# A change to a kernel

A Trainium2 kernel in raw Bass. Each change is traced through the code before it is run; then its result is given, and at the end why.

## The inputs

From the reference program:

~~~python
kernel_name = 'mk_cond_seq_d1_seqx_r4_0b3fc7'
_drawn_inputs = setup_inputs
def setup_inputs(seed: int=0):
    np.random.seed(seed)
    _w = jnp.asarray
    def _rec_inputs():
        import jax
        import jax.numpy as jnp
        _rk = jax.random.key(seed)
        x = -0.0003929 + 0.9999 * jax.random.normal(jax.random.fold_in(_rk, 1), (128, 64, 256), jnp.float32)
        _lenS = 64 - jax.random.randint(jax.random.fold_in(_rk, 7), (128,), 0, max(1, 64 // 4) + 1, jnp.int32)
        _lenS2 = 64 - jax.random.randint(jax.random.fold_in(_rk, 8), (128,), 0, max(1, 64 // 4) + 1, jnp.int32)
        cond_256 = -0.0209273 + 1.04763 * jax.random.normal(jax.random.fold_in(_rk, 11), (128, 64), jnp.float32)
        return (x, cond_256)
    x, cond_256 = _rec_inputs()
    def _L0_cond_setup():
        import jax, jax.numpy as jnp
        import numpy as np
        EPS = 1e-06
        def act_quant(x):
            scale = 127.0 / jnp.clip(jnp.max(jnp.abs(x), axis=-1, keepdims=True), 1e-05, None)
            return jnp.clip(jnp.round(x * scale), -128.0, 127.0) / scale
        def weight_quant(w):
            scale = 1.0 / jnp.clip(jnp.mean(jnp.abs(w)), 1e-05, None)
            return jnp.clip(jnp.round(w * scale), -1.0, 1.0) / scale
        key = jax.random.key(seed)
        k0, k1, k2, k3, k4 = jax.random.split(key, 5)
        B, S, D, FF, C = (4, 1024, 256, 1024, 64)
        return {'x': jax.random.normal(k0, (B, S, D), jnp.float32), 'cond': jax.random.normal(k1, (B, C), jnp.float32), 'norm_w': jax.random.normal(k2, (D, C), jnp.float32) * 0.02, 'up_w': jax.random.normal(k3, (2 * FF, D), jnp.float32) * 0.02, 'down_w': jax.random.normal(k4, (D, FF), jnp.float32) * 0.02}
    _L0_cond_all = _L0_cond_setup()
    _L0_cond_in = {k: v for k, v in _L0_cond_all.items() if k in ('norm_w', 'up_w', 'down_w')}
    del _L0_cond_all
    return {'x': x, 'cond_256': cond_256, 'L0_cond_norm_w': _L0_cond_in['norm_w'], 'L0_cond_up_w': _L0_cond_in['up_w'], 'L0_cond_down_w': _L0_cond_in['down_w']}
def setup_inputs(seed=0):
    import zlib
    import numpy as np
    out = dict(_drawn_inputs(seed))
    spreads = {}
    factors = {'cond_256': 8.0, 'L0_cond_norm_w': 8.0}
    for name, (base, spread) in spreads.items():
        noise = np.random.default_rng([zlib.crc32(name.encode()), seed]).standard_normal(out[name].shape)
        drawn = base * np.exp(spread * noise) if base else spread * noise
        out[name] = jnp.asarray(drawn.astype(out[name].dtype))
    for name, factor in factors.items():
        out[name] = (out[name] * factor).astype(out[name].dtype)
    return out
~~~

## The kernel

This version passes the check below. Parts that the changes do not touch are left out, as marked.

~~~python
import concourse.bass as bass
from concourse import mybir
from contextlib import ExitStack
def cond_bitlinear_ffn(nc: bass.Bass, x, cond_norm, up_wT, down_wT, out):
    fp32, fp16, bf16 = mybir.dt.float32, mybir.dt.float16, mybir.dt.bfloat16
    int16, int32 = mybir.dt.int16, mybir.dt.int32
    ALU, ACT, AX = mybir.AluOpType, mybir.ActivationFunctionType, mybir.AxisListType
    P = 128
    B, S, D = x.shape
    C = cond_norm.shape[0]
    FF = down_wT.shape[0]
    KD = D // P
    NF = FF // P
    NG = 4
    TOK = NG * P
    NT = B * S // TOK
    G = NT * NG
    BT = TOK // S
    SP_B = P // BT
    CW = 512
    NJ = FF // CW
    VAL, GATE = 0, 1
    AHEAD = 2
    F32G = 2
    XS, HS, QS, US, HA = 6, 3, 6, 3, 4
    DEQ = 16
    W0, W1 = 12, 62
    NP = (W1 - W0) // 2
    NPH = NJ * NP
    AS_HERE = (2, W1 - 2)
    A22, A11, A12 = 0, 1, 2
    S1, S2, S3, S4 = 0, 1, 2, 3
    EPS = 1e-6
    QMIN = 1e-5
    TINY = 1e-30
    TOP, H_ROOM = 2.0 ** 10, 2.0 ** -2
    EXP_BITS = 0x7F800000
    GRID = 2.0 ** -24
    x_tiles = x.rearrange("b s d -> (b s) d").rearrange("(t p n) d -> t p (n d)", p=P, n=NG)
    out_tiles = out.rearrange("b s d -> (b s) d").rearrange("(t p n) d -> t p (n d)", p=P, n=NG)
    def quantised(g):
        if g < 8:
            return max(0, g - 2)
        return min(G, g - 1 if g < W1 else g)
    def downed(g):
        behind = 5 if g < 10 else 4 if g < W1 else 3 if g < G else 0
        return max(0, min(G, g - behind))
    def paired(g):
        return W0 <= g < W1
    def hcount(g):
        return g + 1 - F32G if g < W0 else W0 - F32G + g - W1 + 1
    def hgroup(i):
        return i + F32G if i < W0 - F32G else W1 + i - (W0 - F32G)
    def unit(g, j):
        return NJ * g + j if g < W0 else NJ * W0 + NJ * (g - W1) + j
    def before(u):
        return u - US + 1
    def last_early(place):
        last = NJ * W0 - 1
        return last - (last - place) % US + 1
    scale_dram = nc.dram_tensor("scale_dram", [B, D], fp32).ap()
    ctx = ExitStack()
    with ctx:
        def sb(name, shape, dt):
            return ctx.enter_context(nc.sbuf_tensor(name, shape, dt))
        def pb(name, shape, dt=fp32):
            return ctx.enter_context(nc.psum_tensor(name, shape, dt))
        def sem(name):
            return ctx.enter_context(nc.semaphore(name))
        ident = sb("ident", [P, P], fp32)
        ident_16 = sb("ident_16", [P, P], fp16)
        ones = sb("ones", [P, P], fp32)
        half_neg = sb("half_neg", [P, NG], fp32)
# ... lines 74 to 89 left out
        comp = sb("comp", [P, NJ, 2], fp32)
# ... lines 91 to 122 left out
        val_b = sb("val_b", [P, NJ, CW], fp32)
        hT = sb("hT", [P, HS, 2, KD, P], fp16)
        gel = sb("gel", [P, US + 1, CW], fp32)
        act_h = sb("act_h", [P, HA, NJ, CW], fp32)
        tmax = sb("tmax", [P, 2], fp32)
        tmax_last = sb("tmax_last", [P, 4], fp32)
        tclip = sb("tclip", [P, 2], fp32)
        trec = sb("trec", [P, 2], fp32)
        deq = sb("deq", [P, DEQ], fp32)
        q_grid = sb("q_grid", [P, 2, FF], fp16)
        q_last = sb("q_last", [P, FF], fp16)
        qT = sb("qT", [P, QS, NF, P], fp16)
        qT_last = sb("qT_last", [P, NF, P], fp16)
        y_out = sb("y_out", [P, 2, NG, D], fp32)
        ps_gate = [pb(f"ps_gate{i}", [P, CW]) for i in range(US)]
        ps_val = [pb(f"ps_val{i}", [P, CW]) for i in range(US)]
        ps_y = [pb(f"ps_y{i}", [P, CW]) for i in range(2)]
        ps_grow = [ps_gate[0], ps_gate[1]]
        ps_cross = [ps_val[0], ps_val[1]]
        ps_first = [ps_gate[2], ps_val[2]]
        u_last = unit(G - 1, NJ - 1)
        last_bank = {G - 3: ps_val[unit(G - 1, 0) % US], G - 2: ps_gate[unit(G - 1, 1) % US]}
        def y_bank(g):
            return last_bank.get(g, ps_y[g % 2])
        ps_awake, ps_scaleT, ps_rep = ps_gate[2], ps_val[2], ps_val[2]
        ps_xT, ps_nat, ps_chain = ps_y[0], ps_y[1], ps_y[1]
        cond_loaded = sem("cond_loaded")
        w_loaded = [[sem(f"w_loaded{j}{s}") for s in range(2)] for j in range(NJ)]
        dw_loaded = sem("dw_loaded")
        x_first = [sem(f"x_first{i}") for i in range(F32G)]
        x_loaded = [sem(f"x_loaded{i}") for i in range(XS)]
# ... lines 154 to 168 left out
        wt_ready = sem("wt_ready")
# ... lines 170 to 184 left out
        h_a_ready = sem("h_a_ready")
# ... lines 186 to 218 left out
        last_qT = [sem(f"last_qT{j}") for j in range(NJ)]
# ... lines 220 to 234 left out
        gate_ready = sem("gate_ready")
        val_ready = sem("val_ready")
# ... lines 237 to 239 left out
        def _(sp):
            def load_w(j, s):
                sp.dma_start(w_in[:, j, s, :, :], up_wT[:, j, s, :, :]).then_inc(w_loaded[j][s], 16)
            def load_x(t):
                if t >= XS:
                    sp.wait_ge(y_summed, NG * (t - XS + 1))
                sp.dma_start(x_sb[:, t % XS, :, :].rearrange("p n d -> p (n d)"), x_tiles[t, :, :])\
                    .then_inc(x_loaded[t % XS], 16)
# ... lines 248 to 258 left out
            def turn_h(g):
                i = hcount(g) - 1
                sp.wait_ge(lo_ready, hcount(g))
                if i >= HS:
                    sp.wait_ge(val_ready, unit(hgroup(i - HS), NJ - 1) + 1)
                sp.dma_start_transpose(out=hT[:, i % HS, :, :, :].rearrange("p s k t -> p (s k) t"),
                                       in_=h_hl[:, g % 2, :, :].rearrange("p s d -> p (s d)"))\
# ... lines 266 to 280 left out
            def turn_q(g):
                sp.wait_ge(q_ready, g + 1)
                if g >= QS:
                    sp.wait_ge(y_ready, g - QS + 1)
                sp.dma_start_transpose(out=qT[:, g % QS, :, :], in_=q_grid[:, g % 2, :])\
                    .then_inc(qT_loaded[g % QS], 16)
            def store(t):
                sp.wait_ge(y_summed, NG * (t + 1))
                sp.dma_start(out_tiles[t, :, :], y_out[:, t % 2, :, :].rearrange("p n d -> p (n d)"))\
                    .then_inc(y_stored[t % 2], 16)
# ... lines 291 to 316 left out
            def turn_quantised(g):
                for i in range(quantised(g - 1), min(quantised(g), G - 1)):
                    turn_q(i)
# ... lines 320 to 356 left out
        def _(pool):
            def rms_of(t, lo=0, hi=NG):
                i = t + 1 if t or lo else 0
                pool.wait_ge(msq_ready, i + 1)
                nc.gpsimd.tensor_tensor(msq_eps[:, t % 2, lo:hi], msq[:, t % 2, lo:hi], eps[:, lo:hi], ALU.add)\
                    .then_inc(rms_step, 1)
                pool.wait_ge(rms_step, i + 1)
                if t == 2:
                    pool.wait_ge(rms_s_ready, 1)
                    pool.wait_ge(h_ready, NJ * F32G)
                nc.gpsimd.tensor_tensor(rms[:, t % 2, lo:hi], msq_eps[:, t % 2, lo:hi], half_neg[:, lo:hi], ALU.pow)\
                    .then_inc(rms_ready, 1)
                if t:
                    scale_rms(t)
# ... lines 371 to 383 left out
            def low_part(g):
                pool.wait_ge(hi_ready, hcount(g))
                nc.gpsimd.tensor_tensor(h_hl[:, g % 2, 1, :], h[:, g % 2, :], h_hl[:, g % 2, 0, :], ALU.subtract)\
                    .then_inc(lo_ready, 1)
# ... lines 388 to 399 left out
            def own_low(i):
                pool.wait_ge(own_hi, i + 1)
                nc.gpsimd.tensor_tensor(own_hl[:, i % 2, 1, :, :], own[:, i % 2, 1:4, :], own_hl[:, i % 2, 0, :, :],
                                        ALU.subtract).then_inc(own_lo, 1)
            def sums_low(i):
                pool.wait_ge(sums_hi, i + 1)
                nc.gpsimd.tensor_tensor(sums_hl[:, i % 2, 1, :, :], sums[:, i % 2, :, :], sums_hl[:, i % 2, 0, :, :],
                                        ALU.subtract).then_inc(sums_lo, 1)
            def h_b(p):
                g, j = W0 + 2 * (p // NJ) + 1, p % NJ
                pool.wait_ge(val_b_ready, p + 1)
                pool.wait_ge(gelu_b_ready, p + 1)
                pool.wait_ge(q_ready, g - HA + 1)
                nc.gpsimd.tensor_tensor(act_h[:, g % HA, j, :], val_b[:, p % 2, :], gel[:, 2 + p % 2, :], ALU.mult)\
                    .then_inc(h_b_ready, 1)
            def weight_sums(j):
                pool.wait_ge(wlo_ready, 2 * j + 2)
                pool.wait_ge(whi_ready, 2 * j + 2)
                pool.wait_ge(val_ready, NJ * F32G)
                for s in (GATE, VAL):
                    pool.wait_ge(w_loaded[j][s], 16)
                (g0, g1), (v0, v1) = [[w_in[:, j, s, k, :] for k in range(KD)] for s in (GATE, VAL)]
                nc.gpsimd.tensor_tensor(g0, v0, g0, ALU.subtract).then_inc(wt_sum, 1)
                pool.wait_ge(wt_sum, 4 * j + 1)
                nc.gpsimd.tensor_tensor(v0, v1, v0, ALU.subtract).then_inc(wt_sum, 1)
                pool.wait_ge(wt_sum, 4 * j + 2)
                nc.gpsimd.tensor_tensor(v1, v1, g0, ALU.subtract).then_inc(wt_sum, 1)
                pool.wait_ge(wt_sum, 4 * j + 3)
                nc.gpsimd.tensor_tensor(g1, g1, v1, ALU.subtract).then_inc(wt_sum, 1)
# ... lines 429 to 443 left out
            def next_rms(g):
                if g % NG == 1 and g // NG + 1 < NT:
                    rms_of(g // NG + 1)
            for g in range(F32G, W0):
                if g + AHEAD < W0:
                    low_part(g + AHEAD)
                else:
                    pair_sums(g + AHEAD - W0)
                    own_low(g + AHEAD - W0)
                    sums_low(g + AHEAD - W0)
                next_rms(g)
                if g in (3, 4):
                    weight_sums(g - 3)
            rms_of(W0 // NG + 1)
            for p in range(NPH):
                i, g = p // NJ, W0 + p
                if p % NJ == 0:
                    if p:
                        h_b(p - 1)
                    if i + 2 < NP:
                        pair_sums(i + 2)
                    elif i + 2 == NP:
                        low_part(W1)
                        low_part(W1 + 1)
                else:
                    if i + 2 < NP:
# ... lines 470 to 474 left out
                    h_b(p - 1)
            h_b(NPH - 1)
            for g in range(W1, G - AHEAD):
                low_part(g + AHEAD)
        @block.scalar
        def _(act):
# ... lines 481 to 489 left out
            def high_part(g):
                i = hcount(g) - 1
                act.wait_ge(hmul_ready, hcount(g))
                if i >= 2:
                    act.wait_ge(hT_loaded[(i - 2) % HS], 16 * ((i - 2) // HS + 1))
                nc.scalar.copy(h_hl[:, g % 2, 0, :], h[:, g % 2, :]).then_inc(hi_ready, 1)
            def w_high(j):
                act.wait_ge(recip_ready, 1 + j)
                for s in (GATE, VAL):
                    col = 1 + 2 * j + (s if j == 0 else 0)
                    nc.scalar.activation(w_hi[:, j, s, :, :], w_in[:, j, s, :, :], ACT.Copy,
                                         scale=recip[:, col:col + 1]).then_inc(whi_ready, 1)
            def gelu(g, j):
                u = unit(g, j)
                if g < F32G:
                    act.wait_ge(rms_ready, 1)
                    scale = rms[:, 0, g:g + 1]
                else:
                    scale = comp[:, j, GATE:GATE + 1]
                if g == F32G:
                    act.wait_ge(comp_ready, j + 1)
                if NJ * W0 <= u < NJ * W0 + US:
                    if u % US == 2:
                        act.wait_ge(h_b_ready, NPH - 1)
                    else:
                        act.wait_ge(h_a_ready, NPH - 1 + u % US)
                elif u >= US:
                    act.wait_ge(h_ready, before(u))
                act.wait_ge(gate_ready, u + 1)
                nc.scalar.activation(gel[:, u % US, :], ps_gate[u % US][:, :], ACT.Gelu, scale=scale)\
                    .then_inc(gelu_ready, 1)
            def own_high(i):
                act.wait_ge(pair_mul, 2 * i + 2)
                if i >= 2:
                    act.wait_ge(own_loaded[i % 2], 16 * (i // 2))
                nc.scalar.copy(own_hl[:, i % 2, 0, :, :], own[:, i % 2, 1:4, :]).then_inc(own_hi, 1)
            def sums_high(i):
                act.wait_ge(pair_sum, 4 * i + 4)
                if i >= 2:
                    act.wait_ge(sums_loaded[i % 2], 16 * (i // 2))
                nc.scalar.copy(sums_hl[:, i % 2, 0, :, :], sums[:, i % 2, :, :]).then_inc(sums_hi, 1)
# ... lines 531 to 539 left out
            def copy_cross(p):
                act.wait_ge(cross_ready, p + 1)
                if p >= 2:
                    act.wait_ge(val_b_ready, p - 1)
                nc.scalar.copy(cross[:, p % 2, :], ps_cross[p % 2][:, :]).then_inc(cross_copied, 1)
            def gelu_a(p):
                act.wait_ge(h_a_ready if p >= 2 else h_ready, p - 1 if p >= 2 else last_early(p % 2))
                act.wait_ge(gate_a_ready, p + 1)
                nc.scalar.activation(gel[:, p % 2, :], ps_first[p % 2][:, :], ACT.Gelu, scale=comp[:, 1, GATE:GATE + 1])\
                    .then_inc(gelu_a_ready, 1)
            def gelu_b(p):
# ... lines 551 to 554 left out
                act.wait_ge(gate_b_ready, p + 1)
                nc.scalar.activation(gel[:, 2 + p % 2, :], ps_grow[p % 2][:, :], ACT.Gelu, scale=comp[:, 1, GATE:GATE + 1])\
                    .then_inc(gelu_b_ready, 1)
            def quantise_here(g):
                if g == AS_HERE[0]:
                    act.wait_ge(q_ready, g)
                act.wait_ge(qT_loaded[(g - 2) % QS], 16 * ((g - 2) // QS + 1))
                act.wait_ge(trec_ready, g + 1)
                nc.scalar.activation(q_grid[:, g % 2, :], act_h[:, g % HA, :, :].rearrange("p j c -> p (j c)"), ACT.Copy,
                                     scale=trec[:, g % 2:g % 2 + 1]).then_inc(q_ready, 1)
            def weight_sum_high(j, s):
                act.wait_ge(wt_sum, 4 * (j + 1))
                act.wait_ge(recip_ready, 2)
                nc.scalar.activation(wt_hi[:, j, s, :, :], w_in[:, j, s, :, :], ACT.Copy, scale=recip[:, 3:4])\
                    .then_inc(wt_hi_ready, 1)
            def last_take():
                act.wait_ge(last_turned[0], 1)
                nc.scalar.copy(qT_last[:, 0:NF // NJ, :].rearrange("p f t -> p (f t)").bitcast(int16),
                               ps_gate[(u_last + 1) % US][:, :].bitcast(int16)[:, 0:CW]).then_inc(last_qT[0], 1)
            for n in range(F32G):
                nc.scalar.dma_start(x_sb[:, 0, n, :], x_tiles[0, :, n * D:(n + 1) * D]).then_inc(x_first[n], 16)
            act.wait_ge(const_ready, 1)
            nc.scalar.activation(table[:, :], half_neg[:, 0:1], ACT.Gelu).then_inc(table_ready, 1)
            square(0, 0)
            square(0, 1).then_inc(msq_ready, 1)
            square(0, 2)
            square(0, 3).then_inc(msq_ready, 1)
            gelu(0, 0)
# ... lines 583 to 592 left out
            def squares(t, n):
                if 2 <= t < NT:
                    square(t, n)
                    ins = square(t, n + 1)
                    if n == 2:
                        ins.then_inc(msq_ready, 1)
            for g in range(F32G, W0):
# ... lines 600 to 603 left out
                    own_high(g + AHEAD - W0)
                if g == 3:
                    act.wait_ge(dw_loaded, 16)
                    nc.scalar.activation(dw_abs[:, :, :], dw[:, :, :], ACT.Abs, accum_out=dsum[:, :])\
                        .then_inc(dsum_ready, 1)
                if g == 5:
                    act.wait_ge(drec_ready, 1)
                    nc.scalar.activation(dw_int[:, :, :], dw[:, :, :], ACT.Copy, scale=drec[:, 0:1])\
                        .then_inc(dwint_ready, 1)
                if g == 4:
                    weight_sum_high(0, GATE)
                    weight_sum_high(0, VAL)
                if g in (6, 7):
                    weight_sum_high(1, (GATE, VAL)[g - 6])
                if g % NG < 2:
                    squares(g // NG + 1, 2 * (g % NG))
                elif g + 2 >= W0:
                    squares(W0 // NG + 1, 2 * (g + 2 - W0))
                    sums_high(g + 2 - W0)
                gelu(g, 0)
                for i in range(max(AS_HERE[0], quantised(g - 1)), quantised(g)):
                    quantise_here(i)
            gelu(W0 - 1, 1)
            def one_square(t, n):
                if t < NT:
                    ins = square(t, n)
                    if n == NG - 1:
                        ins.then_inc(msq_ready, 1)
            for p in range(NPH):
                i, g = p // NJ, W0 + p
                copy_one(p)
# ... lines 635 to 664 left out
        def _(dve):
            count = [0]
            def chain(ins):
                count[0] += 1
                ins.then_inc(setup_step, 1)
                dve.wait_ge(setup_step, count[0])
            def power_of_two(i, lo, hi):
                n = hi - lo
                dve.wait_ge(row_ready, i + 1)
# ... lines 674 to 677 left out
                nc.vector.tensor_scalar(top_diag[0:n, i, 0:n], ident[0:n, 0:n], top_pow[0:n, i:i + 1], None, ALU.mult)\
                    .then_inc(top_ready, 1)
            def take_power(i, lo, hi):
                dve.wait_ge(spread_ready, i + 1)
                nc.vector.reciprocal(recip[:, lo:hi], ps_chain[:, P:P + hi - lo]).then_inc(recip_ready, 1)
                chain(nc.vector.tensor_copy(power[:, lo:hi], ps_chain[:, P:P + hi - lo]))
            def weight_comp(j):
                lo = 1 + 2 * j
                both = power[:, lo:lo + 2] if j == 0 else power[:, lo:lo + 1].broadcast_to([P, 2])
                nc.vector.tensor_scalar(comp[:, j, :], both, power[:, 0:1], 1.0 / H_ROOM, ALU.mult, ALU.mult)\
                    .then_inc(comp_ready, 1)
            def joint_weights():
                nc.vector.tensor_scalar(ratio[:, :], power[:, 1:3], recip[:, 3:4], None, ALU.mult).then_inc(ratio_ready, 1)
                nc.vector.tensor_scalar(least[:, :], recip[:, 3:4], recip[:, 0:1], H_ROOM * QMIN / (127.0 * GRID),
                                        ALU.mult, ALU.mult).then_inc(ratio_ready, 1)
                dve.wait_ge(ratio_ready, 2)
                dve.wait_ge(whi_ready, 2)
                for part, to in ((w_hi, wj_hi), (w_lo, wj_lo)):
                    nc.vector.tensor_scalar(to[:, 0:2, :], part[:, 0, GATE, :, :], ratio[:, GATE:GATE + 1], None, ALU.mult)\
                        .then_inc(wj_ready, 1)
                    nc.vector.tensor_scalar(to[:, 2, :], part[:, 0, VAL, 1, :], ratio[:, VAL:VAL + 1], None, ALU.mult)\
                        .then_inc(wj_ready, 1)
            def weight_sum_low(j, s):
                dve.wait_ge(wt_hi_ready, 2 * j + (1 if s == GATE else 2))
                nc.vector.scalar_tensor_tensor(wt_lo[:, j, s, :, :], w_in[:, j, s, :, :], recip[:, 3:4],
                                               wt_hi[:, j, s, :, :], ALU.mult, ALU.subtract).then_inc(wt_ready, 1)
            def first_scale():
                dve.wait_ge(scaleT_summed, 1)
                nc.vector.tensor_scalar(scaleT[:, :, :].rearrange("p k b -> p (k b)"), ps_scaleT[:, 0:KD * BT], 1.0, None,
                                        ALU.add).then_inc(scaleT_ready, 1)
                dve.wait_ge(scaleT_ready, 1)
            def take_xT(g):
                dve.wait_ge(xT_turned, g + 1)
                nc.vector.tensor_tensor(hT32[:, g, :, :].rearrange("p k (b s) -> p (k b) s", s=SP_B),
                                        ps_xT[:, 0:D].rearrange("p (c s) -> p c s", s=SP_B),
                                        scaleT[:, :, :].rearrange("p k b -> p (k b)").unsqueeze(2)
                                        .broadcast_to([P, KD * BT, SP_B]), ALU.mult).then_inc(hT32_ready, 1)
            def scale_max():
                dve.wait_ge(nat_summed, 1)
                nc.vector.tensor_scalar(scale_nat[:, :], ps_nat[:, 0:D], 1.0, None, ALU.add).then_inc(scale_ready, 1)
                dve.wait_ge(scale_ready, 1)
                nc.vector.tensor_reduce(maxima[:, 0:1], scale_nat[:, :], AX.X, ALU.max, apply_absolute_value=True)\
                    .then_inc(wmax_ready, 1)
            def scale_first_tile():
                dve.wait_ge(rep_summed, 1)
                nc.vector.tensor_scalar(scale_tok[:, 0, :], ps_rep[:, 0:D], 1.0, None, ALU.add)\
                    .then_inc(scale0_ready, 1)
# ... lines 725 to 732 left out
            def weight_low(j, s):
                col = 1 + 2 * j + (s if j == 0 else 0)
                dve.wait_ge(whi_ready, 2 * j + (1 if s == GATE else 2))
                nc.vector.scalar_tensor_tensor(w_lo[:, j, s, :, :], w_in[:, j, s, :, :], recip[:, col:col + 1],
                                               w_hi[:, j, s, :, :], ALU.mult, ALU.subtract).then_inc(wlo_ready, 1)
            def scale_rms():
                dve.wait_ge(rms_ready, 2)
                nc.vector.tensor_scalar(rms_s[:, 0, :], rms[:, 0, :], recip[:, 0:1], H_ROOM, ALU.mult, ALU.mult)\
                    .then_inc(rms_s_ready, 1)
            def scale_h(g):
                t, n = g // NG, g % NG
                if n == 0 or g == F32G:
                    dve.wait_ge(rms_s_ready, t + 1)
                    dve.wait_ge(x_loaded[t % XS], 16 * (t // XS + 1))
                    if t == 0:
                        dve.wait_ge(scale0_ready, 1)
                    else:
                        dve.wait_ge(scale_loaded[t % 2], 16 * ((t + 1) // 2 if t % 2 else t // 2))
                if paired(g):
                    i, m = divmod(g - W0, 2)
                    if i >= 2:
                        dve.wait_ge(own_lo, i - 1)
                        dve.wait_ge(pair_sum, 4 * (i - 1))
                    at = KD * (1 - m)
                    nc.vector.scalar_tensor_tensor(own[:, i % 2, at:at + KD, :].rearrange("p k c -> p (k c)"),
                                                   x_sb[:, t % XS, n, :], rms_s[:, t % 2, n:n + 1], scale_tok[:, t % 2, :],
                                                   ALU.mult, ALU.mult).then_inc(pair_mul, 1)
                    return
                if hcount(g) > 2:
                    dve.wait_ge(lo_ready, hcount(g) - 2)
                nc.vector.scalar_tensor_tensor(h[:, g % 2, :], x_sb[:, t % XS, n, :], rms_s[:, t % 2, n:n + 1],
                                               scale_tok[:, t % 2, :], ALU.mult, ALU.mult).then_inc(hmul_ready, 1)
            def combine(g, j):
                u = unit(g, j)
                if g < F32G:
                    dve.wait_ge(rms_ready, 1)
                    scale = rms[:, 0, g:g + 1]
                else:
                    scale = comp[:, j, VAL:VAL + 1]
                if g == F32G:
                    dve.wait_ge(comp_ready, j + 1)
                if g - HA >= AS_HERE[0]:
                    dve.wait_ge(q_ready, g - HA + 1)
                dve.wait_ge(gelu_ready, u + 1)
                dve.wait_ge(val_ready, u + 1)
                nc.vector.scalar_tensor_tensor(act_h[:, g % HA, j, :], ps_val[u % US][:, :], scale, gel[:, u % US, :],
                                               ALU.mult, ALU.mult).then_inc(h_ready, 1)
            def u2_cross(p):
                dve.wait_ge(cross_copied, p + 1)
                dve.wait_ge(u2_ready, p + 1)
                nc.vector.tensor_tensor(ps_cross[p % 2][:, :], ps_grow[p % 2][:, :], cross[:, p % 2, :], ALU.add)\
                    .then_inc(u2_crossed, 1)
            def u3_cross(p):
                dve.wait_ge(u3_ready, p + 1)
                if p >= 2:
                    dve.wait_ge(h_b_ready, p - 1)
                nc.vector.tensor_tensor(val_b[:, p % 2, :], ps_grow[p % 2][:, :], cross[:, p % 2, :], ALU.add)\
                    .then_inc(val_b_ready, 1)
            def h_a(p):
                g, j = W0 + 2 * (p // NJ), p % NJ
                dve.wait_ge(q_ready, g - HA + 1)
                dve.wait_ge(gelu_a_ready, p + 1)
                dve.wait_ge(val_a_ready, p + 1)
                nc.vector.tensor_tensor(act_h[:, g % HA, j, :], ps_cross[p % 2][:, :], gel[:, p % 2, :], ALU.mult)\
                    .then_inc(h_a_ready, 1)
            def token_scale(g):
                i = g % 2
                if paired(g):
                    dve.wait_ge((h_a_ready, h_b_ready)[(g - W0) % 2], NJ * ((g - W0) // 2 + 1))
                else:
                    dve.wait_ge(h_ready, unit(g, NJ - 1) + 1)
                nc.vector.tensor_reduce(tmax[:, i:i + 1], act_h[:, g % HA, :, :], AX.XY, ALU.max,
                                        apply_absolute_value=True).then_inc(tmax_ready, 1)
                dve.wait_ge(tmax_ready, g + 1)
                low = least[:, 0:1] if paired(g) else QMIN / (127.0 * GRID)
                nc.vector.tensor_scalar(tclip[:, i:i + 1], tmax[:, i:i + 1], 1.0 / (127.0 * GRID), low, ALU.mult, ALU.max)\
                    .then_inc(tclip_ready, 1)
                if AS_HERE[0] <= g - 2 < AS_HERE[1]:
                    dve.wait_ge(q_ready, g - 1)
                dve.wait_ge(tclip_ready, g + 1)
                nc.vector.reciprocal(trec[:, i:i + 1], tclip[:, i:i + 1]).then_inc(trec_ready, 1)
            def dequant_scale(g):
                if g >= DEQ:
                    dve.wait_ge(y_summed, g - DEQ + 1)
                n = 2 if g == G - 1 else 1 if paired(g) else 0
                nc.vector.tensor_scalar(deq[:, g % DEQ:g % DEQ + 1], tclip[:, g % 2:g % 2 + 1], dunit[:, n:n + 1], None,
                                        ALU.mult).then_inc(deq_ready, 1)
            def quantise(g):
                i = g % 2
# ... lines 822 to 826 left out
                nc.vector.tensor_scalar(q_grid[:, i, :], act_h[:, g % HA, :, :].rearrange("p j c -> p (j c)"),
                                        trec[:, i:i + 1], None, ALU.mult).then_inc(q_ready, 1)
            def quantise_last():
                g = G - 1
                dve.wait_ge(trec_ready, g + 1)
                for j in range(NJ):
                    nc.vector.tensor_scalar(q_last[:, j * CW:(j + 1) * CW], act_h[:, g % HA, j, :], trec[:, g % 2:g % 2 + 1],
                                            127.0 * GRID, ALU.mult, ALU.mult).then_inc(q_half, 1)
            def sum_y(g):
                t, n = g // NG, g % NG
                if n == 0 and t >= 2:
                    dve.wait_ge(y_stored[t % 2], 16 * (t // 2))
                dve.wait_ge(deq_ready, g + 1)
                dve.wait_ge(y_ready, g + 1)
                nc.vector.scalar_tensor_tensor(y_out[:, t % 2, n, :], y_bank(g)[:, 0:D], deq[:, g % DEQ:g % DEQ + 1],
                                               x_sb[:, t % XS, n, :], ALU.mult, ALU.add).then_inc(y_summed, 1)
            def sum_downed(g):
                for i in range(downed(g - 2), min(downed(g - 1), G - 1)):
                    sum_y(i)
            def last_part(lo, hi, i):
                u = unit(G - 1, NJ - 1)
                dve.wait_ge(gelu_ready, u + 1)
                dve.wait_ge(last_half, i + 1)
                nc.vector.scalar_tensor_tensor(act_h[:, (G - 1) % HA, NJ - 1, lo:hi], ps_val[(u + i) % US][:, 0:hi - lo],
                                               comp[:, NJ - 1, VAL:VAL + 1], gel[:, u % US, lo:hi], ALU.mult, ALU.mult)\
                    .then_inc(last_h, 1)
                dve.wait_ge(last_h, i + 1)
                nc.vector.tensor_reduce(tmax_last[:, 1 + i:2 + i], act_h[:, (G - 1) % HA, NJ - 1, lo:hi], AX.X, ALU.max,
                                        apply_absolute_value=True).then_inc(last_max, 1)
            def last_group():
                g, i = G - 1, (G - 1) % 2
                dve.wait_ge(ident16_ready, 1)
                dve.wait_ge(h_ready, unit(G - 1, 0) + 1)
                nc.vector.tensor_reduce(tmax_last[:, 0:1], act_h[:, g % HA, 0, :], AX.X, ALU.max,
                                        apply_absolute_value=True).then_inc(last_max, 1)
                last_part(0, CW // 2, 0)
                last_part(CW // 2, CW, 1)
                dve.wait_ge(last_max, 3)
                nc.vector.tensor_reduce(tclip[:, i:i + 1], tmax_last[:, :], AX.X, ALU.max).then_inc(tclip_ready, 1)
                dve.wait_ge(tclip_ready, g + 1)
                nc.vector.reciprocal(trec[:, i:i + 1], tclip[:, i:i + 1]).then_inc(trec_ready, 1)
                quantise_last()
                dequant_scale(g)
                sum_y(g - 4)
                dve.wait_ge(last_turned[1], 1)
                nc.vector.tensor_copy(qT_last[:, NF // NJ:NF, :].rearrange("p f t -> p (f t)").bitcast(int16),
                                      ps_gate[(u_last + 2) % US][:, :].bitcast(int16)[:, 0:CW]).then_inc(last_qT[1], 1)
                sum_y(g - 3)
                sum_y(g - 2)
                sum_y(g - 1)
                dve.wait_ge(deq_ready, g + 1)
                dve.wait_ge(y_ready, g + 1)
                nc.vector.scalar_tensor_tensor(y_out[:, (NT - 1) % 2, NG - 1, :], ps_y[g % 2][:, 0:D],
                                               deq[:, g % DEQ:g % DEQ + 1], x_sb[:, (NT - 1) % XS, NG - 1, :],
                                               ALU.mult, ALU.add).then_inc(last_y, 1)
            def down_weight_mean():
                dve.wait_ge(dtotal_ready, 1)
                chain(nc.vector.tensor_scalar(dmean[:, :], ps_y[1][:, 0:1], 1.0 / (D * FF), QMIN, ALU.mult, ALU.max))
                nc.vector.reciprocal(drec[:, :], dmean[:, :]).then_inc(drec_ready, 1)
                nc.vector.tensor_copy(dunit[:, 0:1], dmean[:, :])
                nc.vector.tensor_scalar(dunit[:, 1:2], dmean[:, :], comp[:, 1, GATE:GATE + 1], None, ALU.mult)
                chain(nc.vector.tensor_scalar(dunit[:, 2:3], dmean[:, :], 1.0 / (127.0 * GRID), None, ALU.mult))
            def ternary_down_weights():
                dve.wait_ge(dwint_ready, 1)
                nc.vector.tensor_scalar(dw_q[:, :, :], dw_int[:, :, :], 1.0, -1.0, ALU.min, ALU.max)\
                    .then_inc(dw_ready, 1)
# ... lines 893 to 930 left out
            for g in range(F32G, W0):
# ... lines 932 to 941 left out
                sum_downed(g)
                combine(g, 0)
                if g == 5:
                    ternary_down_weights()
                    weight_sum_low(0, GATE)
                if g == 6:
                    weight_sum_low(0, VAL)
                if g == 7:
                    joint_weights()
                if g in (9, 10):
                    weight_sum_low(1, (GATE, VAL)[g - 9])
            combine(W0 - 1, 1)
            for p in range(NPH):
                i, g = p // NJ, W0 + p
                if p:
                    h_a(p - 1)
                for n in range(quantised(g - 1), quantised(g)):
                    token_scale(n)
                    dequant_scale(n)
                u2_cross(p)
                sum_downed(g)
                if p % NJ == 0:
                    if i + 2 < NP:
                        scale_h(g + 4)
                        scale_h(g + 5)
                    elif i + 2 == NP:
                        scale_h(W1)
                        scale_h(W1 + 1)
                u3_cross(p)
            h_a(NPH - 1)
            for g in range(W1, G):
                if g + AHEAD < G:
                    scale_h(g + AHEAD)
                if g > W1:
                    combine(g - 1, 1)
                sum_downed(g)
# ... lines 978 to 981 left out
        def _(pe):
            def keep_awake(n):
                for _ in range(n):
                    nc.tensor.transpose(ps_awake[:, 0:P], ident[:, :], ident[:, :])
            def first_scale():
                for k in range(KD):
                    ins = nc.tensor.matmul(ps_scaleT[:, k * BT:(k + 1) * BT], norm_sb[:, k * P:(k + 1) * P],
                                           cond_sb[:, 0:BT], start=True, stop=True)
                ins.then_inc(scaleT_summed, 1)
            def turn_x(g):
# ... lines 992 to 996 left out
                ins.then_inc(xT_turned, 1)
            def rows(i, lo, hi, ready):
                pe.wait_ge(wmax_ready, ready)
                if i >= 1:
                    pe.wait_ge(recip_ready, i)
                nc.tensor.transpose(ps_chain[0:hi - lo, 0:P], maxima[:, lo:hi], ident[:, :]).then_inc(row_ready, 1)
            def spread(i, lo, hi):
                pe.wait_ge(top_ready, i + 1)
                n = hi - lo
                nc.tensor.matmul(ps_chain[:, P:P + n], ones[0:n, :], top_diag[0:n, i, 0:n], start=True, stop=True)\
                    .then_inc(spread_ready, 1)
            def project_f32(bank, g, j, s):
                for k in range(KD):
                    ins = nc.tensor.matmul(bank[:, :], hT32[:, g, k, :], w_in[:, j, s, k, :], start=(k == 0),
                                           stop=(k == KD - 1))
                return ins
            def project(bank, g, j, s):
                parts = hT[:, (hcount(g) - 1) % HS, :, :, :]
                for k in range(KD):
# ... lines 1016 to 1022 left out
                return ins
            def product(bank, left, right, start):
                (left_hi, left_lo), (hi, lo) = left, right
                nc.tensor.matmul(bank[:, :], left_hi, hi, start=start, stop=False, skip_group_check=not start)
                nc.tensor.matmul(bank[:, :], left_hi, lo, start=False, stop=False, skip_group_check=not start)
                return nc.tensor.matmul(bank[:, :], left_lo, hi, start=False, stop=True, skip_group_check=not start)
            def block(p, b):
                return [ownT[:, p // NJ % 2, part, b, :] for part in range(2)]
            def block_sum(p, b):
                return [sumsT[:, p // NJ % 2, part, b, :] for part in range(2)]
            def weight(p, s, k):
                if p % NJ == 1:
                    return w_hi[:, 1, s, k, :], w_lo[:, 1, s, k, :]
                n = k if s == GATE else 2
                return wj_hi[:, n, :], wj_lo[:, n, :]
            def weight_sum(p, s, k):
                return wt_hi[:, p % NJ, s, k, :], wt_lo[:, p % NJ, s, k, :]
            def product_four(p):
                pe.wait_ge(val_b_ready, p + 1)
                product(ps_grow[p % 2], block(p, A22), weight_sum(p, GATE, 1), False).then_inc(gate_b_ready, 1)
            def phase(p):
                i, g = p // NJ, W0 + p
                grow, over, one = ps_grow[p % 2], ps_cross[p % 2], ps_first[p % 2]
                if p % NJ == 0:
                    pe.wait_ge(own_loaded[i % 2], 16 * (i // 2 + 1))
                if p == 0:
                    pe.wait_ge(wj_ready, 4)
                    pe.wait_ge(wt_ready, 4)
                if p < 2:
                    pe.wait_ge(gelu_ready, last_early(p))
                else:
                    pe.wait_ge(gelu_b_ready, p - 1)
                product(grow, block(p, A11), weight(p, GATE, 0), True).then_inc(one_ready, 1)
                if p % NJ == 0:
                    pe.wait_ge(sums_loaded[i % 2], 16 * (i // 2 + 1))
                if p < 2:
                    pe.wait_ge(h_ready, last_early(p))
                else:
                    pe.wait_ge(h_a_ready, p - 1)
                product(over, block_sum(p, S1), weight_sum(p, GATE, 0), True).then_inc(cross_ready, 1)
                if p:
                    product_four(p - 1)
                pe.wait_ge(one_copied, p + 1)
                product(grow, block_sum(p, S2), weight_sum(p, VAL, 1), False).then_inc(u2_ready, 1)
                product(one, block(p, A12), weight(p, GATE, 1), False).then_inc(gate_a_ready, 1)
                downs(g)
                pe.wait_ge(u2_crossed, p + 1)
                product(grow, block_sum(p, S3), weight_sum(p, VAL, 0), False).then_inc(u3_ready, 1)
                product(over, block_sum(p, S4), weight(p, VAL, 1), False).then_inc(val_a_ready, 1)
            def half(g, j, s):
                u = unit(g, j)
                if NJ * W0 <= u < NJ * W0 + US:
                    n = u % US
                    if s == GATE:
                        pe.wait_ge(*((gelu_b_ready, NPH - 1 + n) if n < 2 else (gelu_a_ready, NPH - 1)))
                    else:
                        pe.wait_ge(*((h_a_ready, NPH - 1 + n) if n < 2 else (gelu_a_ready, NPH)))
                elif u >= US:
                    pe.wait_ge(gelu_ready if s == GATE else h_ready, before(u))
                if g < F32G:
                    if g == 0:
                        pe.wait_ge(w_loaded[j][s], 16)
                    if j == 0 and s == GATE:
                        pe.wait_ge(hT32_ready, g + 1)
                else:
                    if g == F32G:
                        pe.wait_ge(whi_ready, 2 * j + (1 if s == GATE else 2))
                    if j == 0 and s == GATE:
                        i = hcount(g) - 1
                        pe.wait_ge(hT_loaded[i % HS], 16 * (i // HS + 1))
                into = project_f32 if g < F32G else project
                if s == GATE:
                    into(ps_gate[u % US], g, j, s).then_inc(gate_ready, 1)
                else:
                    into(ps_val[u % US], g, j, s).then_inc(val_ready, 1)
            def last_val():
                g, j = G - 1, NJ - 1
                u = unit(g, j)
                left = hT[:, (hcount(g) - 1) % HS, :, :, :]
                for i in range(2):
                    lo, hi = i * CW // 2, (i + 1) * CW // 2
                    pe.wait_ge(h_ready, before(u + i))
                    bank = ps_val[(u + i) % US]
                    parts = [(left[:, p, k, :], w, k) for p, w in ((0, w_hi), (0, w_lo), (1, w_hi)) for k in range(KD)]
                    for m, (part, w, k) in enumerate(parts):
                        ins = nc.tensor.matmul(bank[:, 0:CW // 2], part, w[:, j, VAL, k, lo:hi], start=(m == 0),
                                               stop=(m == len(parts) - 1))
                    ins.then_inc(last_half, 1)
            def last_turn():
                pe.wait_ge(ident16_ready, 2)
                pe.wait_ge(gelu_ready, unit(G - 1, NJ - 1) + 1)
                for j in range(NJ):
                    pe.wait_ge(q_half, j + 1)
                    bank = ps_gate[(u_last + 1 + j) % US][:, :].bitcast(fp16)
                    for f in range(NF // NJ):
                        c = j * CW + f * P
                        ins = nc.tensor.transpose(bank[:, f * P:(f + 1) * P], q_last[:, c:c + P], ident_16[:, :])
                    ins.then_inc(last_turned[j], 1)
            def last_down():
                g = G - 1
                pe.wait_ge(y_summed, G - 4)
                for f in range(NF):
                    if f % (NF // NJ) == 0:
                        pe.wait_ge(last_qT[f // (NF // NJ)], 1)
                    ins = nc.tensor.matmul(ps_y[g % 2][:, 0:D], qT_last[:, f, :], dw_q[:, f, :], start=(f == 0),
                                           stop=(f == NF - 1))
                ins.then_inc(y_ready, 1)
            def down(g):
                if g == 0:
                    pe.wait_ge(dw_ready, 1)
                if g == G - 3:
                    pe.wait_ge(h_ready, unit(G - 1, 0) + 1)
                elif g == G - 2:
                    pe.wait_ge(gelu_ready, unit(G - 1, 1) + 1)
                elif g >= 2:
                    pe.wait_ge(y_summed, g - 1)
# ... lines 1139 to 1168 left out
            def downs(g):
                for i in range(downed(g - 1), min(downed(g), G - 1)):
                    if i == G - 2:
                        last_turn()
                    down(i)
# ... lines 1174 to 1196 left out
def chunks_first(up_w):
    ff, k = 512, 128
    w = up_w.reshape(2, up_w.shape[0] // (2 * ff), ff, up_w.shape[1] // k, k)
    return w.transpose(4, 1, 0, 3, 2).copy()
def kernel(x, cond_256, L0_cond_norm_w, L0_cond_up_w, L0_cond_down_w):
# ... lines 1202 to 1212 left out
    args = [nc.dram_tensor(name, a.shape, _mybir.dt.from_np(a.dtype), kind="ExternalInput").ap()
            for name, a in laid_out.items()]
    out = nc.dram_tensor("out", laid_out["x"].shape, _mybir.dt.float32, kind="ExternalOutput").ap()
# ... lines 1216 to 1219 left out
~~~

## The check

Each version is built for the chip and then run in the instruction-level simulator with its race detector on. The run must end, and the outputs must be finite and agree with the reference within bounds. A version can fail by a data race, a semaphore race, a deadlock, NaN or inf, wrong values, a read of memory that it has not written, or a refusal by the build. The simulator fills memory that was never written with NaN and refuses most reads of bytes that still belong to an earlier tile.

## Change 1, to the kernel above

~~~diff
--- before.py
+++ after.py
@@ -24,7 +24,7 @@
     F32G = 2
     XS, HS, QS, US, HA = 6, 3, 6, 3, 4
     DEQ = 16
-    W0, W1 = 12, 62
+    W0, W1 = 8, 62
     NP = (W1 - W0) // 2
     NPH = NJ * NP
     AS_HERE = (2, W1 - 2)
@@ -39,7 +39,7 @@
     x_tiles = x.rearrange("b s d -> (b s) d").rearrange("(t p n) d -> t p (n d)", p=P, n=NG)
     out_tiles = out.rearrange("b s d -> (b s) d").rearrange("(t p n) d -> t p (n d)", p=P, n=NG)
     def quantised(g):
-        if g < 8:
+        if g < 20:
             return max(0, g - 2)
         return min(G, g - 1 if g < W1 else g)
     def downed(g):
@@ -53,6 +53,8 @@
         return i + F32G if i < W0 - F32G else W1 + i - (W0 - F32G)
     def unit(g, j):
         return NJ * g + j if g < W0 else NJ * W0 + NJ * (g - W1) + j
+    def at(u):
+        return u % US if u < NJ * W0 else (u - NJ * W0) % US
     def before(u):
         return u - US + 1
     def last_early(place):
@@ -141,7 +143,7 @@
         ps_cross = [ps_val[0], ps_val[1]]
         ps_first = [ps_gate[2], ps_val[2]]
         u_last = unit(G - 1, NJ - 1)
-        last_bank = {G - 3: ps_val[unit(G - 1, 0) % US], G - 2: ps_gate[unit(G - 1, 1) % US]}
+        last_bank = {G - 3: ps_val[at(unit(G - 1, 0))], G - 2: ps_gate[at(unit(G - 1, 1))]}
         def y_bank(g):
             return last_bank.get(g, ps_y[g % 2])
         ps_awake, ps_scaleT, ps_rep = ps_gate[2], ps_val[2], ps_val[2]
@@ -452,8 +454,8 @@
                     own_low(g + AHEAD - W0)
                     sums_low(g + AHEAD - W0)
                 next_rms(g)
-                if g in (3, 4):
-                    weight_sums(g - 3)
+                if g in (2, 3):
+                    weight_sums(g - 2)
             rms_of(W0 // NG + 1)
             for p in range(NPH):
                 i, g = p // NJ, W0 + p
@@ -509,14 +511,14 @@
                 if g == F32G:
                     act.wait_ge(comp_ready, j + 1)
                 if NJ * W0 <= u < NJ * W0 + US:
-                    if u % US == 2:
+                    if at(u) == 2:
                         act.wait_ge(h_b_ready, NPH - 1)
                     else:
-                        act.wait_ge(h_a_ready, NPH - 1 + u % US)
+                        act.wait_ge(h_a_ready, NPH - 1 + at(u))
                 elif u >= US:
                     act.wait_ge(h_ready, before(u))
                 act.wait_ge(gate_ready, u + 1)
-                nc.scalar.activation(gel[:, u % US, :], ps_gate[u % US][:, :], ACT.Gelu, scale=scale)\
+                nc.scalar.activation(gel[:, at(u), :], ps_gate[at(u)][:, :], ACT.Gelu, scale=scale)\
                     .then_inc(gelu_ready, 1)
             def own_high(i):
                 act.wait_ge(pair_mul, 2 * i + 2)
@@ -570,7 +572,7 @@
             def last_take():
                 act.wait_ge(last_turned[0], 1)
                 nc.scalar.copy(qT_last[:, 0:NF // NJ, :].rearrange("p f t -> p (f t)").bitcast(int16),
-                               ps_gate[(u_last + 1) % US][:, :].bitcast(int16)[:, 0:CW]).then_inc(last_qT[0], 1)
+                               ps_gate[at(u_last + 1)][:, :].bitcast(int16)[:, 0:CW]).then_inc(last_qT[0], 1)
             for n in range(F32G):
                 nc.scalar.dma_start(x_sb[:, 0, n, :], x_tiles[0, :, n * D:(n + 1) * D]).then_inc(x_first[n], 16)
             act.wait_ge(const_ready, 1)
@@ -610,11 +612,13 @@
                     act.wait_ge(drec_ready, 1)
                     nc.scalar.activation(dw_int[:, :, :], dw[:, :, :], ACT.Copy, scale=drec[:, 0:1])\
                         .then_inc(dwint_ready, 1)
+                if g == 3:
+                    weight_sum_high(0, GATE)
                 if g == 4:
-                    weight_sum_high(0, GATE)
                     weight_sum_high(0, VAL)
-                if g in (6, 7):
-                    weight_sum_high(1, (GATE, VAL)[g - 6])
+                    weight_sum_high(1, GATE)
+                if g == 6:
+                    weight_sum_high(1, VAL)
                 if g % NG < 2:
                     squares(g // NG + 1, 2 * (g % NG))
                 elif g + 2 >= W0:
@@ -775,7 +779,7 @@
                     dve.wait_ge(q_ready, g - HA + 1)
                 dve.wait_ge(gelu_ready, u + 1)
                 dve.wait_ge(val_ready, u + 1)
-                nc.vector.scalar_tensor_tensor(act_h[:, g % HA, j, :], ps_val[u % US][:, :], scale, gel[:, u % US, :],
+                nc.vector.scalar_tensor_tensor(act_h[:, g % HA, j, :], ps_val[at(u)][:, :], scale, gel[:, at(u), :],
                                                ALU.mult, ALU.mult).then_inc(h_ready, 1)
             def u2_cross(p):
                 dve.wait_ge(cross_copied, p + 1)
@@ -847,8 +851,8 @@
                 u = unit(G - 1, NJ - 1)
                 dve.wait_ge(gelu_ready, u + 1)
                 dve.wait_ge(last_half, i + 1)
-                nc.vector.scalar_tensor_tensor(act_h[:, (G - 1) % HA, NJ - 1, lo:hi], ps_val[(u + i) % US][:, 0:hi - lo],
-                                               comp[:, NJ - 1, VAL:VAL + 1], gel[:, u % US, lo:hi], ALU.mult, ALU.mult)\
+                nc.vector.scalar_tensor_tensor(act_h[:, (G - 1) % HA, NJ - 1, lo:hi], ps_val[at(u + i)][:, 0:hi - lo],
+                                               comp[:, NJ - 1, VAL:VAL + 1], gel[:, at(u), lo:hi], ALU.mult, ALU.mult)\
                     .then_inc(last_h, 1)
                 dve.wait_ge(last_h, i + 1)
                 nc.vector.tensor_reduce(tmax_last[:, 1 + i:2 + i], act_h[:, (G - 1) % HA, NJ - 1, lo:hi], AX.X, ALU.max,
@@ -870,7 +874,7 @@
                 sum_y(g - 4)
                 dve.wait_ge(last_turned[1], 1)
                 nc.vector.tensor_copy(qT_last[:, NF // NJ:NF, :].rearrange("p f t -> p (f t)").bitcast(int16),
-                                      ps_gate[(u_last + 2) % US][:, :].bitcast(int16)[:, 0:CW]).then_inc(last_qT[1], 1)
+                                      ps_gate[at(u_last + 2)][:, :].bitcast(int16)[:, 0:CW]).then_inc(last_qT[1], 1)
                 sum_y(g - 3)
                 sum_y(g - 2)
                 sum_y(g - 1)
@@ -948,8 +952,6 @@
                     weight_sum_low(0, VAL)
                 if g == 7:
                     joint_weights()
-                if g in (9, 10):
-                    weight_sum_low(1, (GATE, VAL)[g - 9])
             combine(W0 - 1, 1)
             for p in range(NPH):
                 i, g = p // NJ, W0 + p
@@ -958,8 +960,12 @@
                 for n in range(quantised(g - 1), quantised(g)):
                     token_scale(n)
                     dequant_scale(n)
+                if p == 0:
+                    weight_sum_low(1, GATE)
                 u2_cross(p)
                 sum_downed(g)
+                if p == 0:
+                    weight_sum_low(1, VAL)
                 if p % NJ == 0:
                     if i + 2 < NP:
                         scale_h(g + 4)
@@ -1047,7 +1053,8 @@
                     pe.wait_ge(own_loaded[i % 2], 16 * (i // 2 + 1))
                 if p == 0:
                     pe.wait_ge(wj_ready, 4)
-                    pe.wait_ge(wt_ready, 4)
+                if p < NJ:
+                    pe.wait_ge(wt_ready, 2 * (p + 1))
                 if p < 2:
                     pe.wait_ge(gelu_ready, last_early(p))
                 else:
@@ -1072,7 +1079,7 @@
             def half(g, j, s):
                 u = unit(g, j)
                 if NJ * W0 <= u < NJ * W0 + US:
-                    n = u % US
+                    n = at(u)
                     if s == GATE:
                         pe.wait_ge(*((gelu_b_ready, NPH - 1 + n) if n < 2 else (gelu_a_ready, NPH - 1)))
                     else:
@@ -1092,9 +1099,9 @@
                         pe.wait_ge(hT_loaded[i % HS], 16 * (i // HS + 1))
                 into = project_f32 if g < F32G else project
                 if s == GATE:
-                    into(ps_gate[u % US], g, j, s).then_inc(gate_ready, 1)
-                else:
-                    into(ps_val[u % US], g, j, s).then_inc(val_ready, 1)
+                    into(ps_gate[at(u)], g, j, s).then_inc(gate_ready, 1)
+                else:
+                    into(ps_val[at(u)], g, j, s).then_inc(val_ready, 1)
             def last_val():
                 g, j = G - 1, NJ - 1
                 u = unit(g, j)
@@ -1102,7 +1109,7 @@
                 for i in range(2):
                     lo, hi = i * CW // 2, (i + 1) * CW // 2
                     pe.wait_ge(h_ready, before(u + i))
-                    bank = ps_val[(u + i) % US]
+                    bank = ps_val[at(u + i)]
                     parts = [(left[:, p, k, :], w, k) for p, w in ((0, w_hi), (0, w_lo), (1, w_hi)) for k in range(KD)]
                     for m, (part, w, k) in enumerate(parts):
                         ins = nc.tensor.matmul(bank[:, 0:CW // 2], part, w[:, j, VAL, k, lo:hi], start=(m == 0),
@@ -1113,7 +1120,7 @@
                 pe.wait_ge(gelu_ready, unit(G - 1, NJ - 1) + 1)
                 for j in range(NJ):
                     pe.wait_ge(q_half, j + 1)
-                    bank = ps_gate[(u_last + 1 + j) % US][:, :].bitcast(fp16)
+                    bank = ps_gate[at(u_last + 1 + j)][:, :].bitcast(fp16)
                     for f in range(NF // NJ):
                         c = j * CW + f * P
                         ins = nc.tensor.transpose(bank[:, f * P:(f + 1) * P], q_last[:, c:c + P], ident_16[:, :])
~~~

### Trace

1. The hunks in order.
- `W0` goes from 12 to 8. This moves every range, `NP` (25 to 27), `NPH` (50 to 54), `hcount`, `unit`, `last_early` and the pair phases.
- `quantised`: the lag of two extends to g < 20. It drives `trec`, `q_grid`, `act_h`, `q_ready`.
- New `at(u)`; `last_bank` uses it.
- Pool: `weight_sums(0)`, `weight_sums(1)` move to g = 2, 3 (`w_in`, `wt_sum`).
- `gelu`, `combine`, `half`, `last_val`, `last_part`, `last_turn`, `last_take`, `last_group`: `u % US` becomes `at(u)` (banks `ps_gate`, `ps_val`, slots of `gel`).
- Scalar: the four `weight_sum_high` calls move to g = 3, 4, 4, 6.
- Vector: `weight_sum_low(1, ...)` moves from g = 9, 10 into p = 0.
- Tensor: `wt_ready` 4 at p = 0 becomes 2 at p = 0 and 4 at p = 1.

2. Sizes. 128·64 tokens over 512 give NT = 16, G = 64, NJ = 2, US = 3. Early units are 0..15; late ones are (62,0)=16, (62,1)=17, (63,0)=18, (63,1)=19. `at` gives 0, 1, 2, 0. In the old code units 24..27 also gave 0, 1, 2, 0. `at(u_last + 1)` = 1 and `at(u_last + 2)` = 2, as 28 % 3 and 29 % 3 did. `last_bank` is `ps_val[2]` for 61 and `ps_gate[0]` for 62. The late placement is unchanged.

3. Are late banks guarded correctly? Unit 16 gate waits `gelu_b_ready` 53, so `gelu_b(52)` has read `ps_grow[0]`. Its val waits `h_a_ready` 53, the reader of `ps_cross[0]`. Unit 17 waits for 54 on each. Unit 18 waits `gelu_a_ready` 53 for `ps_first[0]` and 54 for `ps_first[1]`. Unit 19 takes the `before` branch: 19 - 3 + 1 = 17, and unit 16 is the 17th Gelu. `last_val` waits 17 then 18 for banks 0 and 1, whose readers were units 16 and 17. All match.

4. Does the early-to-phase handover hold when 16 is not a multiple of three? `last_early(0)` = 15 - 15%3 + 1 = 16, unit 15 in bank 0. `last_early(1)` = 15 - 14%3 + 1 = 14, unit 13 in bank 1. `last_early(2)` = 15, unit 14. `phase` waits `gelu_ready` and `h_ready` on the first two of these, and `gelu_a` waits `h_ready` on them for `gel`. The formula is general. `copy_one` and `gelu_b` are partly unseen.

5. The name `at`: `scale_h` assigns `at = KD * (1 - m)`. That makes a local of `scale_h` only, which never calls the function, so `combine` and `last_part` still see the helper.

6. h ring. `hcount(7)` = 6, `hcount(62)` = 7, so i = 6, slot 0. `turn_h(62)` waits `val_ready` for `hgroup(3)` = 5, unit 11, value 12: the last user of slot 0. `high_part(62)` waits for i = 4, group 6, of the same parity. `scale_h(62)` waits `lo_ready` 5, group 6's low part. Consistent.

7. In-place sums moved earlier: can they overwrite `w_in` before a reader ends? `weight_sums(j)` waits `wlo_ready` and `whi_ready` 2j+2 and `val_ready` 4, which cover the splits and all float32 projections. Those waits travel with the call. Can Pool stall everyone? At g = 3 it has already issued `low_part(5)`. Group 2's second half needs the low weights of j = 1 anyway, and Vector's `scale_h(6)` needs only `lo_ready` 3. No cycle appears in the printed waits.

8. Scalar at g = 3 waits `wt_sum` 4 (Pool g = 2); at g = 4 it waits 8 (Pool g = 3, after `low_part(5)`, whose high part lies two groups ahead of g = 3). `wt_hi_ready` counts (0,G), (0,V), (1,G), (1,V) = 1..4, the order which `weight_sum_low` expects: 1 at g = 5, 2 at g = 6, 3 and 4 at p = 0.

9. Does Tensor read `wt_lo` too early, or lock with Vector? Phase 0 uses `weight_sum(0, ...)`, index 0, and `wt_ready` 2 covers both sides. `product_four(0)` in phase 1 also uses index 0. Phase 1 uses index 1 behind `wt_ready` 4. Vector issues (1, GATE) before `u2_cross(0)` and (1, VAL) after `sum_downed(8)`. `u2_cross(0)` depends on phase 0 only, and phase 0 does not need counts 3 and 4. `sum_downed(8)` is `sum_y(1)`, fed by `down(1)` of g = 7. So phase 1's wait is met.

10. Quantisation lag. In phase g below 20 the scaled group is g - 3. p = 0: group 5, `h_ready` 12. p = 3 (g = 11): group 8, `h_a_ready` 2, already issued. `h_a(2)` in p = 3 waits `q_ready` 7, group 6 quantised in phase 9. `h_b(0)` waits 6, group 5 in phase 8. With this lag of two, `h_b(2m)` needs the group quantised in phase 2m, which needs only `h_b(2m-3)`. No loop.

11. The jump at g = 20: `range(17, 19)`. `token_scale(17)` waits `h_b_ready` 10. `token_scale(18)` waits `h_a_ready` 12, and `h_a(11)` was just issued. It also waits `q_ready` 17 before reusing `trec[0]`, met by phase 19. `quantise_here(18)` waits for transpose 16, turned in the earlier `turn_quantised(19)`. The two `dequant_scale` calls follow their own scales, so `tclip` parity is safe. These end well.

12. Down projections meet the phases earlier: g = 10 runs `down(4)` and `down(5)`. `down(5)` waits `y_summed` 4. `sum_y(3)` sits in Vector's `sum_downed(10)`, after `u2_cross(2)`, whose `u2_ready` is issued before `downs(10)`, and `down(3)` ran at g = 9. No cycle. Group 5 was quantised in phase 8.

13. Statistics. Scalar: tile 2 squared at g = 4, 5; tile 3 at g = 6, 7. Pool: `rms_of(2)` at g = 5, `rms_of(3)` after the loop, with `msq_ready` 4 and 5. `scale_h(8)` is wanted at g = 6 and `scale_h(12)` in p = 0. Both are supplied. The guards in `scale_rms` and the sync queue's `load_scale` placement are left out and are not guessed at.

14. Legality and values: no new operand type, and no new engine reaches PSUM. Groups 8..11 now use the joint weights and `least`, made at g = 7 and awaited by `ratio_ready` 2 and `wj_ready` 4. Arithmetic is that of the other pairs, so their error should be like theirs.

15. Forecast. No printed line yields a fault. The riskiest new access is phase 1's read of `wt_lo[:, 1]`, closed by `pe.wait_ge(wt_ready, 2 * (p + 1))`. The remaining risk lies in unseen scheduling around `W0`. A pass is expected.

Verdict before the run: it passes the check (chance of passing: 80 in 100).

### Result

The version passed the check. It also gave the right result on a Trainium2 chip.

## Why change 1 passed

A near version deadlocked:

~~~text
DeadlockException: Deadlock detected!
simulate(): machine quiescent with 8 timeline(s) still parked — deadlock:
  Core 0: PE waits for ACT, ACT waits for PE.
  Core 0: PE is stuck at I-6391 (EventSemaphore, just before kernel.py:1020): gelu_b_ready (Sem153) is 53 and must be >= 54. ACT I-2402 (Activation, kernel.py:556) would add 1, but comes 2 instructions after I-2399, where ACT is stuck.
  Core 0: ACT is stuck at I-2399 (Activation, kernel.py:519): gate_ready (Sem208) is 16 and must be >= 17. PE I-6397 (Matmult, kernel.py:1025) would add 1, but comes 6 instructions after I-6391, where PE is stuck; 3 more instructions would add to it.
[cut]
~~~

From that version to this one (the hunks that bear on the fault; 7 others are left out):

~~~diff
--- before.py
+++ after.py
@@ -54,4 +54,6 @@
     def unit(g, j):
         return NJ * g + j if g < W0 else NJ * W0 + NJ * (g - W1) + j
+    def at(u):
+        return u % US if u < NJ * W0 else (u - NJ * W0) % US
     def before(u):
         return u - US + 1
@@ -510,12 +512,12 @@
                     act.wait_ge(comp_ready, j + 1)
                 if NJ * W0 <= u < NJ * W0 + US:
-                    if u % US == 2:
+                    if at(u) == 2:
                         act.wait_ge(h_b_ready, NPH - 1)
                     else:
-                        act.wait_ge(h_a_ready, NPH - 1 + u % US)
+                        act.wait_ge(h_a_ready, NPH - 1 + at(u))
                 elif u >= US:
                     act.wait_ge(h_ready, before(u))
                 act.wait_ge(gate_ready, u + 1)
-                nc.scalar.activation(gel[:, u % US, :], ps_gate[u % US][:, :], ACT.Gelu, scale=scale)\
+                nc.scalar.activation(gel[:, at(u), :], ps_gate[at(u)][:, :], ACT.Gelu, scale=scale)\
                     .then_inc(gelu_ready, 1)
             def own_high(i):
@@ -1078,5 +1080,5 @@
                 u = unit(g, j)
                 if NJ * W0 <= u < NJ * W0 + US:
-                    n = u % US
+                    n = at(u)
                     if s == GATE:
                         pe.wait_ge(*((gelu_b_ready, NPH - 1 + n) if n < 2 else (gelu_a_ready, NPH - 1)))
@@ -1098,7 +1100,7 @@
                 into = project_f32 if g < F32G else project
                 if s == GATE:
-                    into(ps_gate[u % US], g, j, s).then_inc(gate_ready, 1)
-                else:
-                    into(ps_val[u % US], g, j, s).then_inc(val_ready, 1)
+                    into(ps_gate[at(u)], g, j, s).then_inc(gate_ready, 1)
+                else:
+                    into(ps_val[at(u)], g, j, s).then_inc(val_ready, 1)
             def last_val():
                 g, j = G - 1, NJ - 1
~~~

With `W0` = 8 the late units are 16 to 19. The place most easily broken is the handover from the last pair phases to unit 16. `at(u)` restarts the late units at place 0, so `n = at(u)` makes Tensor wait for `gelu_b_ready` NPH - 1 = 53, and unit 16 fills `ps_gate[0]`, last read by `gelu_b(52)`.

The near version used `u % US`, and 16 % 3 = 1. Its wait was therefore `gelu_b_ready` 54, which needs `gelu_b(53)`. The message shows the Scalar order: I-2399, the Gelu of unit 16, waits for `gate_ready` 17, and I-2402, which would bring `gelu_b_ready` from 53 to 54 and so is `gelu_b(53)`, comes 2 instructions later. I-6397, whose increment would bring 17, stands behind I-6391, so each engine waits for the other.

With 12, unit 24 had 24 % 3 = 0, so the old kernel asked only for NPH - 1 = 49 and was protected by that multiple of three. The rule comes from the code and the message: a wait may not need an increment that the other engine issues only after an instruction which itself waits for work queued behind this wait.

The trace in hindsight. Step 3 decided it, with step 2's places 0, 1, 2, 0: "Unit 16 gate waits `gelu_b_ready` 53". Step 3 checked bank readers but not the Scalar order, in which unit 16's Gelu stands ahead of the last `gelu_b`; that order lies in left-out lines and only the message shows it. Step 15 named `wt_lo[:, 1]` as the riskiest access, while the near run broke at the handover. Steps 4 and 13 left `copy_one`, `gelu_b`, `scale_rms` and `load_scale` open; the simulator pass settles these for the checker, and the chip run gave the right result. Steps 9 to 12, on the split `wt_ready` wait and the longer lag (two instead of one for g from 8 to 19), recount correctly from the printed lines; the order of Scalar's calls within a phase is left out, and the run settles it.

To carry over. When a phase boundary moves, recompute the ring place of the first unit after it: a place taken modulo the ring from a global count may select a later count of the wait. Then check whether the other engine issues that increment before or after the instruction that needs this unit.
